# A change to a kernel

A Trainium2 kernel in Tile for eight cores. Each change is traced through the code before it is run; then its result is given, and at the end why.

## The inputs

From the reference program:

~~~python
kernel_name = 'mk_prb_d1_jaxref_r4_564115'
~~~

The reference program's inputs, by name, type and shape, before any split over the cores:

~~~text
L0_attn_x: bfloat16 [8, 1024, 256]
L0_attn_Wq: bfloat16 [256, 256]
L0_attn_bq: bfloat16 [256]
L0_attn_Wk: bfloat16 [256, 256]
L0_attn_bk: bfloat16 [256]
L0_attn_Wv: bfloat16 [256, 256]
L0_attn_bv: bfloat16 [256]
L0_attn_Wo: bfloat16 [256, 256]
L0_attn_bo: bfloat16 [256]
L0_attn_g1: bfloat16 [256]
L0_attn_b1: bfloat16 [256]
L0_attn_W1: bfloat16 [256, 1024]
L0_attn_c1: bfloat16 [1024]
L0_attn_W2: bfloat16 [1024, 256]
L0_attn_c2: bfloat16 [256]
L0_attn_g2: bfloat16 [256]
L0_attn_b2: bfloat16 [256]
L0_ffn_gate_w: bfloat16 [8, 256]
L0_ffn_expert_w: bfloat16 [8, 256, 256]
~~~

## The kernel

This version passes the check below.

~~~python
import ml_dtypes
import numpy as np
from concourse import bass, mybir
from concourse.libnrt import (
    PhysicalAddress,
    get_dma_mask_from_physical,
    logical_to_physical_core_id,
)
BF = mybir.dt.bfloat16
F32 = mybir.dt.float32
I32 = mybir.dt.int32
U32 = mybir.dt.uint32
ALU = mybir.AluOpType
ACTF = mybir.ActivationFunctionType
AX = mybir.AxisListType
S, D, H, HD, FFN, E, NT = 1024, 256, 16, 16, 1024, 8, 8
WIN = 160
PAD = 64
EPS = 1e-5
RANGE = 60
PRO = (64, 0)
def input_shard_spec():
    return {"L0_attn_x": (("core_a", "core_b", "hbm"), None, None)}
def _tables(nc):
    p = np.arange(128)[:, None]
    c = np.arange(32)[None, :]
    first = np.zeros((128, 128), np.float32)
    first[0] = 1.0
    tab = np.concatenate(
        [
            np.eye(128),
            c >= p % 32,
            c <= p % 32,
            first,
            np.broadcast_to(E - np.arange(E), (128, E)),
            (p % 64) // 16 == np.arange(4)[None, :],
            p < np.arange(128)[None, :],
            np.ones((128, 128)),
            np.broadcast_to(128 * np.arange(8), (128, 8)),
            np.broadcast_to(128 * np.tril(np.ones((8, 8)), -1).reshape(-1), (128, 64)),
            np.broadcast_to(np.arange(16), (128, 16)),
        ],
        axis=1,
    )
    return nc.inline_tensor(tab.astype(ml_dtypes.bfloat16), name="tab")
def _band(nc):
    d = np.arange(640)[None, :] - 256 - np.arange(128)[:, None]
    return nc.inline_tensor(np.where(np.abs(d) <= 64, 0.0, -1e30).astype(ml_dtypes.bfloat16), name="band")
def kernel(tc, ins, outs):
    nc = tc.nc
    out = outs[0]
    x = ins["L0_attn_x"]
    V, A, P, PE, SP = nc.vector, nc.scalar, nc.gpsimd, nc.tensor, nc.sync
    from contextlib import ExitStack
    es = ExitStack()
    with es:
        cp = es.enter_context(tc.sbuf_pool(name="const", bufs=1))
        wk = es.enter_context(tc.sbuf_pool(name="work", bufs=3))
        ps_s = es.enter_context(tc.psum_pool(name="ps_s", bufs=2))
        ps_m = es.enter_context(tc.psum_pool(name="ps_m", bufs=2))
        ps_av = es.enter_context(tc.psum_pool(name="ps_av", bufs=2))
        ET = mybir.EngineType
        es_ms = ExitStack()
        es_ms.enter_context(tc.manual_schedule(engines={ET.Pool, ET.SP, ET.PE}))
        def ct(shape, dt, name):
            return cp.tile(shape, dt, name=name)
        def zero(eng, ap):
            eng.memset(ap.bitcast(F32), 0.0)
        xt = ct([128, NT, D], BF, "xt")
        xv = x[:, :, :].rearrange("o (t p) d -> p (o t) d", p=128)
        tab = ct([128, 676], BF, "tabb")
        A.dma_start(out=tab[:], in_=_tables(nc)[:, :])
        for c in range(4):
            SP.dma_start(out=xt[:, 2 * c : 2 * c + 2, :], in_=xv[:, 2 * c : 2 * c + 2, :])
        def load_w(name, kt, n, eng):
            t = ct([128, kt, n], BF, name)
            eng.dma_start(out=t[:], in_=ins[name][:, :].rearrange("(k p) n -> p k n", p=128))
            return t
        ident = tab[:, 0:128]
        tri = tab[:, 128:192].rearrange("p (a c) -> p a c", a=2)
        firstrow = tab[:, 192:320]
        etab = tab[:, 320:328]
        upper = tab[:, 332:460]
        ones = tab[:, 460:588]
        thr = tab[:, 588:596]
        below = tab[:, 596:660].rearrange("p (e f) -> p e f", f=E)
        slot = tab[:, 660:676]
        Wk = load_w("L0_attn_Wk", 2, D, A)
        Wq = load_w("L0_attn_Wq", 2, D, A)
        Wv = load_w("L0_attn_Wv", 2, D, SP)
        def load_pp(name, k):
            t = ct([128, k], BF, name + "_b")
            SP.dma_start(out=t[:], in_=ins[name][:].rearrange("(k p) -> p k", p=128))
            return t
        def load_bc(name):
            t = ct([128, D], BF, name + "_r")
            SP.dma_start(out=t[:], in_=ins[name][:].partition_broadcast(128))
            return t
        def load_row(name):
            t = ct([1, D], BF, name + "_r")
            SP.dma_start(out=t[:], in_=ins[name][:].unsqueeze(0))
            return t
        bqb = load_pp("L0_attn_bq", 2)
        Wo = load_w("L0_attn_Wo", 2, D, SP)
        bvb = load_pp("L0_attn_bv", 2)
        bo = load_row("L0_attn_bo")
        gw = ct([E, D], BF, "gw")
        SP.dma_start(out=gw[:], in_=ins["L0_ffn_gate_w"][:, :])
        ew = ct([128, E, 2, D], BF, "ew")
        ewv = ins["L0_ffn_expert_w"][:, :, :].rearrange("e (f p) h -> p e f h", p=128)
        for c in range(2):
            SP.dma_start(out=ew[:, 4 * c : 4 * c + 4], in_=ewv[:, 4 * c : 4 * c + 4])
        W1 = load_w("L0_attn_W1", 2, FFN, SP)
        b1b = load_pp("L0_attn_b1", 2)
        g1b = load_pp("L0_attn_g1", 2)
        c1b = load_pp("L0_attn_c1", 8)
        c2 = load_row("L0_attn_c2")
        b1r = load_row("L0_attn_b1")
        b2 = load_bc("L0_attn_b2")
        g2 = load_bc("L0_attn_g2")
        W2 = load_w("L0_attn_W2", 8, D, SP)
        kx = ct([128, 2, 2, 16, 4, 32], BF, "kx")
        vs = ct([128, 4, NT, 4, 17], BF, "vs")
        vbdf = [ct([128, 4352], BF, f"vbd{hf}") for hf in range(2)]
        vbd = [v[:].rearrange("p (i s t g d) -> p i s t g d", i=4, s=4, t=4, g=4) for v in vbdf]
        qT = ct([128, 2, S + 2 * PAD], BF, "qT")
        nhalf = ct([128, 8], F32, "nhalf")
        epst = ct([128, 1], F32, "epst")
        sel = ct([128, 4], F32, "sel")
        bq = ct([128, 2], F32, "bq")
        g1 = ct([128, 2], F32, "g1")
        c1 = ct([128, 8], F32, "c1")
        xn = ct([128, NT, D], BF, "xn")
        xnT = ct([128, 2, S], BF, "xnT")
        es_at = ExitStack()
        atp = es_at.enter_context(tc.sbuf_pool(name="attn", bufs=1))
        NPT = 4
        PT = [atp.tile([128, 2, 4, 576], BF, name=f"PT{i}") for i in range(NPT)]
        wz = ct([128, 512], BF, "wz")
        zero(V, wz[:])
        P.memset(epst[:], EPS)
        P.memset(nhalf[:], -0.5)
        dummy = ct([128, 4], F32, "dummy")
        A.activation(dummy[:, 0:1], epst[:], ACTF.Sqrt)
        zero(P, qT[:, :, 0:PAD])
        zero(P, qT[:, :, PAD + S :])
        zero(P, vbdf[0][:])
        P.memset(vs[:, :, :, :, 16:17], 1.0)
        P.tensor_copy(sel[:], tab[:, 328:332])
        zero(P, vbdf[1][:])
        P.tensor_copy(bq[:], bqb[:])
        for t in PT:
            zero(P, t[:, 0, :, 0:64])
            zero(P, t[:, 0, :, 224:352])
            zero(P, t[:, 1, :, 160:288])
            zero(P, t[:, 1, :, 448:512])
        P.tensor_copy(g1[:], g1b[:])
        P.tensor_copy(c1[:], c1b[:])
        cb1 = ct([128, D], BF, "cb1")
        zero(P, cb1[:])
        P.tensor_tensor(out=cb1[0:1, :], in0=c2[:], in1=b1r[:], op=ALU.add)
        NJ = 15
        xs = nc.dram_tensor("xs", [NJ * 128, D], BF)
        ys = nc.dram_tensor("ys", [NJ * 128, D], BF)
        SP.dma_start(out=xs[:, :].rearrange("(j p) d -> p j d", p=128),
                     in_=wz[:, 0:D].unsqueeze(1).to_broadcast([128, NJ, D]))
        wps = ps_av.tile([128, 512], F32, name="av")
        for n in range(26):
            PE.matmul(wps[:], lhsT=wz[:, 0:128], rhs=wz[:], start=True, stop=True)
        mv0 = [wk.tile([128, 2, 2], F32, name=f"mv0{c}") for c in range(4)]
        sds = {}
        def ln0_stats(c):
            for j in range(2):
                st = wk.tile([128, 6], F32, name="st0")
                V.bn_stats(out=st[:], in_=xt[:, 2 * c + j, :])
                V.bn_aggr(out=mv0[c][:, j, :], in_=st[:])
            sds[c] = wk.tile([128, 2], F32, name="sd")
            A.activation(sds[c][:], mv0[c][:, :, 1], ACTF.Sqrt, bias=epst[:])
            if c == 3:
                A.activation(dummy[:, 2:4], sds[c][:], ACTF.Exp, scale=-1.0)
        def ln0_apply(c):
            V.reciprocal(out=mv0[c][:, :, 1], in_=sds[c][:])
            tp = ps_m.tile([128, 2, 256], BF, name="mm")
            for j in range(2):
                t = 2 * c + j
                V.tensor_scalar(
                    out=xn[:, t, :], in0=xt[:, t, :], scalar1=mv0[c][:, j, 0:1], scalar2=mv0[c][:, j, 1:2],
                    op0=ALU.subtract, op1=ALU.mult,
                )
                for k in range(2):
                    PE.transpose(
                        tp[:, k, 128 * j : 128 * j + 128],
                        xn[:, t, 128 * k : 128 * k + 128], ident,
                    )
            A.copy(xnT[:, :, 256 * c : 256 * c + 256], tp[:])
        def proj(hf, pts=(0, 1)):
            cs = slice(512 * hf, 512 * hf + 512)
            for pt in pts:
                pk = ps_s.tile([128, 2, 512], F32, name="s")
                for w, W in enumerate((Wk, Wq)):
                    for k in range(2):
                        PE.matmul(pk[:, w], lhsT=W[:, k, 128 * pt : 128 * pt + 128],
                                  rhs=xnT[:, k, cs], start=k == 0, stop=k == 1)
                kT = wk.tile([128, 16, 32], BF, name="kT")
                A.copy(kT[:].rearrange("p b j -> p (b j)"), pk[:, 0])
                for i in range(4):
                    V.tensor_scalar_mul(kx[:, hf, pt, :, i, :], kT[:], sel[:, i : i + 1])
                qo = qT[:, pt, PAD + 512 * hf : PAD + 512 * hf + 512]
                A.activation(qo, pk[:, 1], ACTF.Identity, bias=bq[:, pt : pt + 1])
        def vproj(t):
            pv = ps_av.tile([128, 4, 4, 16], F32, name="av")
            for k in range(2):
                PE.matmul(pv[:], lhsT=xnT[:, k, 128 * t : 128 * t + 128],
                          rhs=Wv[:, k, :].rearrange("p (g i d) -> p i g d", g=4, i=4),
                          start=k == 0, stop=k == 1)
            if t % 2:
                A.copy(vs[:, :, t, :, 0:16], pv[:])
            else:
                V.tensor_copy(vs[:, :, t, :, 0:16], pv[:])
        vdram = [nc.dram_tensor(f"vdram{hf}", [128, 1088], BF) for hf in range(2)]
        def vspread(hf):
            ts = slice(4 * hf, 4 * hf + 4)
            SP.dma_start(out=vdram[hf].rearrange("p (i t n) -> p i t n", i=4, t=4),
                         in_=vs[:, :, ts].rearrange("p i t g d -> p i t (g d)"))
            for i in range(4):
                SP.dma_start(
                    out=vbd[hf][32 * i : 32 * i + 32, i].rearrange("j s t g d -> j s (t g d)"),
                    in_=vdram[hf].rearrange("(s j) (i n) -> j i s n", s=4, i=4)[:, i])
        gT = ct([128, 2, E], BF, "gT")
        oh = ct([128, NT + 1, E], BF, "oh")
        P.memset(oh[:, NT, :], 0.0)
        posi = ct([128, NT], U32, "posi")
        tei = ct([1, 16], I32, "tei")
        xsb = ct([128, NJ, D], BF, "xsb")
        def gate_transpose():
            gp = ps_m.tile([128, 2, E], BF, name="mm")
            for k in range(2):
                PE.transpose(gp[:, k, :], gw[:, 128 * k : 128 * k + 128], ident[0:E, 0:E])
            A.copy(gT[:], gp[:])
        def gate_scores():
            sc = ps_m.tile([128, NT, E], F32, name="mm")
            for t in range(NT):
                for k in range(2):
                    PE.matmul(sc[:, t, :], lhsT=xnT[:, k, 128 * t : 128 * t + 128], rhs=gT[:, k, :],
                              start=k == 0, stop=k == 1)
            scs = wk.tile([128, NT, E], F32, name="scs")
            V.tensor_copy(scs[:], sc[:])
            mx = wk.tile([128, NT], F32, name="mx")
            V.tensor_reduce(out=mx[:], in_=scs[:], axis=AX.X, op=ALU.max)
            eq = wk.tile([128, NT, E], F32, name="eq")
            eb = etab.unsqueeze(1).to_broadcast([128, NT, E])
            V.tensor_tensor(out=eq[:], in0=scs[:], in1=mx[:].unsqueeze(2).to_broadcast([128, NT, E]), op=ALU.is_ge)
            V.tensor_tensor(out=eq[:], in0=eq[:], in1=eb, op=ALU.mult)
            code = wk.tile([128, NT], F32, name="code")
            V.tensor_reduce(out=code[:], in_=eq[:], axis=AX.X, op=ALU.max)
            V.tensor_tensor(out=oh[:, 0:NT, :], in0=code[:].unsqueeze(2).to_broadcast([128, NT, E]), in1=eb, op=ALU.is_equal)
        def gate_sort():
            rk = ps_m.tile([128, NT + 1, E], F32, name="mm")
            PE.matmul(rk[:], lhsT=upper, rhs=oh[:], start=True, stop=False)
            for t in range(NT):
                PE.matmul(rk[:, t + 1 :, :], lhsT=ones, rhs=oh[:, t : t + 1, :].to_broadcast([128, NT - t, E]),
                          start=False, stop=t == NT - 1)
            rks = wk.tile([128, NT + 1, E], F32, name="rks")
            V.tensor_copy(rks[:], rk[:])
            w = wk.tile([128, 16, E], F32, name="gw0")
            tl = wk.tile([128, E], F32, name="tl")
            V.tensor_tensor(out=w[:, 0:E, :], in0=rks[:, NT, :].unsqueeze(2).to_broadcast([128, E, 8]),
                            in1=thr.unsqueeze(1).to_broadcast([128, E, 8]), op=ALU.is_gt)
            V.tensor_reduce(out=tl[:], in_=w[:, 0:E, :], axis=AX.X, op=ALU.add)
            bs = wk.tile([128, E], F32, name="bs")
            V.tensor_tensor(out=w[:, 0:E, :], in0=below, in1=tl[:].unsqueeze(1).to_broadcast([128, E, E]), op=ALU.mult)
            V.tensor_reduce(out=bs[:], in_=w[:, 0:E, :], axis=AX.X, op=ALU.add)
            po = wk.tile([128, NT, E], F32, name="po")
            V.tensor_tensor(out=po[:], in0=rks[:, 0:NT, :], in1=bs[:].unsqueeze(1).to_broadcast([128, NT, E]), op=ALU.add)
            V.tensor_tensor(out=po[:], in0=po[:], in1=oh[:, 0:NT, :], op=ALU.mult)
            pos = wk.tile([128, NT], F32, name="pos")
            V.tensor_reduce(out=pos[:], in_=po[:], axis=AX.X, op=ALU.add)
            V.tensor_copy(posi[:], pos[:])
            sent = []
            for t in range(NT):
                d = P.indirect_dma_start(
                    out=xs[:, :], out_offset=bass.IndirectOffsetOnAxis(ap=posi[:, t : t + 1], axis=0),
                    in_=xn[:, t, :], in_offset=None)
                for o in sent:
                    tc.declare_no_dep(d.ins, o.ins, reason="distinct rows")
                sent.append(d)
            en = wk.tile([1, E], F32, name="en")
            V.tensor_single_scalar(en[:], bs[0:1, :], 1.0 / 128.0, op=ALU.mult)
            V.tensor_tensor(out=en[:], in0=en[:], in1=tl[0:1, :], op=ALU.add)
            V.tensor_tensor(out=w[0:1], in0=slot[0:1, :].unsqueeze(2).to_broadcast([1, 16, E]),
                            in1=en[:].unsqueeze(1).to_broadcast([1, 16, E]), op=ALU.is_ge)
            te = wk.tile([1, 16], F32, name="te")
            V.tensor_reduce(out=te[:], in_=w[0:1], axis=AX.X, op=ALU.add)
            V.tensor_single_scalar(te[:], te[:], float(E - 1), op=ALU.min)
            V.tensor_copy(tei[:], te[:])
        def load_sorted():
            for h in range(2):
                js = slice(8 * h, min(8 * h + 8, NJ))
                SP.dma_start(out=xsb[:, js, :], in_=xs[:, :].rearrange("(j p) d -> p j d", p=128)[:, js])
        weT = ct([128, E, 2, D], BF, "weT")
        xnb = ct([128, NT, D], BF, "xnb")
        base = ct([128, NT, D], BF, "base")
        c1f = ct([128, 8], F32, "c1f")
        W1g = ct([128, 2, FFN], BF, "W1g")
        dg1 = ct([128, 2, 128], BF, "dg1")
        def fold_wo():
            ro = wk.tile([128, D], BF, name="ro")
            rp = ps_m.tile([128, D], F32, name="mm")
            for k in range(2):
                PE.matmul(rp[:], lhsT=bvb[:, k : k + 1].to_broadcast([128, 128]), rhs=Wo[:, k, :],
                          start=k == 0, stop=False)
            PE.matmul(rp[:], lhsT=firstrow[0:1, :], rhs=bo[:], start=False, stop=True)
            A.copy(ro[:], rp[:])
            V.tensor_tensor(out=xnb[:], in0=xn[:], in1=ro[:].unsqueeze(1).to_broadcast([128, NT, D]), op=ALU.add)
        def fold_w1():
            c1p = ps_m.tile([128, 8], F32, name="mm")
            for f in range(8):
                for k in range(2):
                    PE.matmul(c1p[:, f : f + 1], lhsT=W1[:, k, 128 * f : 128 * f + 128], rhs=b1b[:, k : k + 1],
                              start=k == 0, stop=k == 1)
            V.tensor_tensor(out=c1f[:], in0=c1p[:], in1=c1[:], op=ALU.add)
            for k in range(2):
                V.tensor_scalar_mul(W1g[:, k, :], W1[:, k, :], g1[:, k : k + 1])
                V.tensor_scalar_mul(dg1[:, k, :], ident, g1[:, k : k + 1])
        def we_transpose(e):
            tp = ps_m.tile([128, 2, D], BF, name="mm")
            for k in range(2):
                for f in range(2):
                    PE.transpose(tp[:, k, 128 * f : 128 * f + 128], ew[:, e, f, 128 * k : 128 * k + 128], ident)
            if e % 2:
                A.copy(weT[:, e], tp[:])
            else:
                V.tensor_copy(weT[:, e], tp[:])
        def base_part(c):
            ts = slice(2 * c, 2 * c + 2)
            P.tensor_tensor(out=base[:, ts], in0=xn[:, ts], in1=xt[:, ts], op=ALU.add)
        n1T = ct([128, 2, S], BF, "n1T")
        rec = ct([128, NT, H], F32, "rec")
        obs, ots, us, mvs = {}, {}, {}, {}
        def pwin(tb, pr):
            return PT[tb % NPT][:, pr].rearrange("p g (k c) -> p g k c", c=288)[:, :, :, PRO[pr] : PRO[pr] + WIN]
        def scores(tb, pr, pt):
            v = pwin(tb, pr)
            sp = ps_s.tile([128, 2, 512], F32, name="s")
            for kk in range(2):
                kb = 4 * tb + 2 * pr + kk
                w0 = 32 * kb
                for rr in range(2):
                    PE.matmul(
                        sp[:, rr, WIN * kk : WIN * kk + WIN],
                        lhsT=kx[64 * rr : 64 * rr + 64, kb // 16, pt, kb % 16].rearrange("p i j -> p (i j)"),
                        rhs=qT[64 * rr : 64 * rr + 64, pt, w0 : w0 + WIN],
                        start=True, stop=True,
                    )
            A.activation(v[:, 2 * pt : 2 * pt + 2],
                         sp[:, :, 0 : 2 * WIN].rearrange("p r (k c) -> p r k c", c=WIN),
                         ACTF.Exp, scale=0.25)
        def mask(tb, pr):
            v = pwin(tb, pr)
            for a in range(2):
                (P if a and tb > 3 else V).tensor_tensor(
                    out=v[:, :, :, 128 * a : 128 * a + 32], in0=v[:, :, :, 128 * a : 128 * a + 32],
                    in1=tri[:, a, :].unsqueeze(1).unsqueeze(1).to_broadcast([128, 4, 2, 32]), op=ALU.mult)
        def attend(t, g, av):
            kbs = list(range(max(0, 4 * t - 2), min(31, 4 * t + 5) + 1))
            for n, kb in enumerate(kbs):
                tb, kk = kb // 4, kb % 4
                half = t - (tb - 1 if kk < 2 else tb)
                c0 = 256 * (kk % 2) + 128 * half
                PE.matmul(av[:, g], lhsT=PT[tb % NPT][:, kk // 2, g, c0 : c0 + 128],
                          rhs=vbd[kb // 16][:, :, kb % 4, kb // 4 % 4, g, :], start=n == 0, stop=n == len(kbs) - 1)
        def norm(t, av):
            avv = av[:].rearrange("p g i d -> p (g i) d")
            V.reciprocal(out=rec[:, t, :].unsqueeze(2), in_=avv[:, :, 16:17])
            obs[t] = wk.tile([128, H, HD], BF, name="ob")
            V.tensor_tensor(out=obs[t][:], in0=avv[:, :, 0:16],
                            in1=rec[:, t, :].unsqueeze(2).to_broadcast([128, H, HD]), op=ALU.mult)
        def o_transpose(t):
            tp = ps_m.tile([128, 2, 128], BF, name="mm")
            ob = obs[t][:].rearrange("p h d -> p (h d)")
            for k in range(2):
                PE.transpose(tp[:, k, :], ob[:, 128 * k : 128 * k + 128], ident)
            ots[t] = wk.tile([128, 2, 128], BF, name="OT")
            if t < 5:
                A.copy(ots[t][:], tp[:])
            else:
                V.tensor_copy(ots[t][:], tp[:])
        def o_proj(t):
            pa = ps_m.tile([128, D], F32, name="mm")
            for k in range(2):
                PE.matmul(pa[:], lhsT=ots[t][:, k, :], rhs=Wo[:, k, :], start=k == 0, stop=k == 1)
            us[t] = wk.tile([128, D], F32, name="u")
            V.tensor_tensor(out=us[t][:], in0=pa[:], in1=xnb[:, t, :], op=ALU.add)
            st = wk.tile([128, 6], F32, name="st1")
            mvs[t] = wk.tile([128, 2], F32, name="mv1")
            V.bn_stats(out=st[:], in_=us[t][:])
            V.bn_aggr(out=mvs[t][:], in_=st[:])
            V.tensor_scalar_add(mvs[t][:, 1:2], mvs[t][:, 1:2], EPS)
            P.tensor_tensor(out=mvs[t][:, 1:2], in0=mvs[t][:, 1:2], in1=nhalf[:, 0:1], op=ALU.pow)
        n1s = {}
        def ln1(t):
            n1s[t] = wk.tile([128, D], BF, name="n1")
            V.tensor_scalar(out=n1s[t][:], in0=us[t][:], scalar1=mvs[t][:, 0:1], scalar2=mvs[t][:, 1:2],
                            op0=ALU.subtract, op1=ALU.mult)
        def n1_transpose(t):
            th = ps_m.tile([128, 2, 128], BF, name="mm")
            for k in range(2):
                PE.transpose(th[:, k, :], n1s[t][:, 128 * k : 128 * k + 128], ident)
            if t < 4:
                A.copy(n1T[:, :, 128 * t : 128 * t + 128], th[:])
            else:
                V.tensor_copy(n1T[:, :, 128 * t : 128 * t + 128], th[:])
        moe = ct([128, NT, D], BF, "moe")
        ysb = ct([128, NJ, D], BF, "ysb")
        xsTs = {}
        regs = []
        def load_experts():
            _, vals = nc.values_load_multi_w_load_instructions(
                tei[0:1, 0:NJ], engines=[mybir.EngineType.PE], min_val=0, max_val=E - 1,
                skip_runtime_bounds_check_because="clamped to E - 1 above, and a sum of 0/1 flags is not negative")
            regs.extend(vals)
        def job_transpose(p):
            n = min(2, NJ - 2 * p)
            tp = ps_m.tile([128, 2, 2, 128], BF, name="mm")
            for q in range(n):
                for k in range(2):
                    PE.transpose(tp[:, q, k, :], xsb[:, 2 * p + q, 128 * k : 128 * k + 128], ident)
            xsTs[p] = wk.tile([128, 2, 2, 128], BF, name="xsT")
            A.copy(xsTs[p][:, 0:n], tp[:, 0:n])
        def job_matmul(p):
            n = min(2, NJ - 2 * p)
            pm = ps_m.tile([128, 2, D], F32, name="mm")
            for q in range(n):
                for k in range(2):
                    PE.matmul(pm[:, q], lhsT=xsTs[p][:, q, k, :], rhs=weT[:, bass.ds(regs[2 * p + q], 1), k, :],
                              start=k == 0, stop=k == 1)
            V.tensor_tensor(out=ysb[:, 2 * p : 2 * p + n, :], in0=pm[:, 0:n],
                            in1=b2[:].unsqueeze(1).to_broadcast([128, n, D]), op=ALU.add)
            if p in (3, 7):
                js = slice(8 * (p // 4), 2 * p + n)
                SP.dma_start(out=ys[:, :].rearrange("(j p) d -> p j d", p=128)[:, js], in_=ysb[:, js])
        def expert_gather(t):
            P.indirect_dma_start(
                out=moe[:, t, :], out_offset=None,
                in_=ys[:, :], in_offset=bass.IndirectOffsetOnAxis(ap=posi[:, t : t + 1], axis=0))
        ln0_stats(0)
        ln0_stats(1)
        ln0_apply(0)
        ln0_stats(2)
        ln0_apply(1)
        ln0_stats(3)
        ln0_apply(2)
        ln0_apply(3)
        for c in range(4):
            base_part(c)
        gate_transpose()
        for t in range(4):
            vproj(t)
        vspread(0)
        proj(0)
        gate_scores()
        vproj(4)
        scores(0, 0, 0)
        vproj(5)
        vproj(6)
        scores(0, 0, 1)
        mask(0, 0)
        vproj(7)
        vspread(1)
        scores(0, 1, 0)
        gate_sort()
        load_sorted()
        scores(0, 1, 1)
        mask(0, 1)
        proj(1, [0])
        scores(1, 0, 0)
        fold_wo()
        scores(1, 0, 1)
        mask(1, 0)
        proj(1, [1])
        scores(1, 1, 0)
        we_transpose(0)
        scores(1, 1, 1)
        mask(1, 1)
        jobs = list(range(8))
        pend = []
        def job_step():
            if jobs:
                j = jobs.pop(0)
                job_transpose(j)
                pend.append(j)
            if len(pend) > 1 or (pend and not jobs):
                job_matmul(pend.pop(0))
        okc = ct([128, NT], F32, "okc")
        flag = ct([1, 1], I32, "flag")
        def guard_tile(t):
            lo = wk.tile([128, H], F32, name="lo")
            V.tensor_single_scalar(lo[:], rec[:, t, :], 2.0**-RANGE, op=ALU.is_ge)
            V.scalar_tensor_tensor(out=lo[:], in0=rec[:, t, :], scalar=2.0**RANGE, in1=lo[:],
                                   op0=ALU.is_le, op1=ALU.mult)
            V.tensor_reduce(out=okc[:, t : t + 1], in_=lo[:], axis=AX.X, op=ALU.add)
        def guard_flag():
            okb = wk.tile([128, NT], BF, name="okb")
            V.tensor_copy(okb[:], okc[:])
            cnt = ps_m.tile([1, NT], F32, name="mm")
            PE.matmul(cnt[:], lhsT=ones[:, 0:1], rhs=okb[:], start=True, stop=True)
            cs = wk.tile([1, 1], F32, name="cs")
            V.tensor_reduce(out=cs[:], in_=cnt[:], axis=AX.X, op=ALU.add)
            V.tensor_copy(flag[:], cs[:])
        band = _band(nc)
        GT = ct([128, 4, 8, 256], BF, "GT")
        def ffn1(c, f2s=range(4)):
            for f2 in f2s:
                pf = ps_s.tile([128, 2, 512], F32, name="s")
                for w in range(2):
                    f = 2 * f2 + w
                    for k in range(2):
                        PE.matmul(pf[:, w, 0:256], lhsT=W1g[:, k, 128 * f : 128 * f + 128],
                                  rhs=n1T[:, k, 256 * c : 256 * c + 256], start=k == 0, stop=k == 1)
                for w in range(2):
                    f = 2 * f2 + w
                    A.activation(GT[:, c, f, :], pf[:, w, 0:256], ACTF.Gelu_apprx_tanh, bias=c1f[:, f : f + 1])
        def safe_attention(chunks):
            with tc.sbuf_pool(name="safe", bufs=1) as sf:
                ef = ew[:].rearrange("p e f h -> p (e f h)")
                bc = ef[:, 0:768].bitcast(F32)
                u = ef[:, 768:1280].bitcast(F32)
                kc = ef[:, 1280:1664].rearrange("p (c b j) -> p c b j", c=3, b=4)
                qc = ef[:, 1664:1792]
                ob = ef[:, 1792:2048].rearrange("p (g i d) -> p g i d", g=4, i=4)
                oT = ef[:, 2048:2304].rearrange("p (k q) -> p k q", k=2)
                n1 = ef[:, 2304:2560]
                n1c = ef[:, 2560:3072].rearrange("p (k q) -> p k q", k=2)
                w1c = ef[:, 3072:3328].rearrange("p (k q) -> p k q", k=2)
                xf = xsb[:].rearrange("p j d -> p (j d)")
                sc = xf[:, 0:1536].bitcast(F32).rearrange("p (r n) -> p r n", r=2)
                pb = xf[:, 1536:2304].rearrange("p (r n) -> p r n", r=2)
                pT = xf[:, 2304:3072].rearrange("p (r n) -> p r n", r=2)
                bias = xf[:, 3072:3712]
                A.dma_start(out=bias, in_=band[:, :])
                vc = sf.tile([128, 3, 2, 17], BF, name="vc")
                mx = sf.tile([128, 2], F32, name="smx")
                rc = sf.tile([128, 2], F32, name="rc")
                st = sf.tile([128, 6], F32, name="sst")
                mv = sf.tile([128, 2], F32, name="smv")
                def bound(v, hi):
                    return v.with_bounds(min_val=0, max_val=hi)
                with tc.For_i(0, NT, 1) as t:
                    T0 = bound(t - ((t + 7) >> 3) - ((t + 1) >> 3), NT - 3)
                    V.tensor_copy(bc, bias[:, bass.ds(bound((T0 - t) * 128 + 256, 256), 384)])
                    with tc.For_i(0, 8, 1) as n:
                        pt, i = bound(n >> 2, 1), bound(n % 4, 3)
                        V.tensor_copy(qc, qT[:, bass.ds(pt, 1), bass.ds(t * 128 + PAD, 128)]
                                      .rearrange("p o q -> p (o q)"))
                        for c in range(3):
                            Tc = T0 + c
                            V.tensor_copy(kc[:, c], kx[:, bass.ds(bound(Tc >> 2, 1), 1), bass.ds(pt, 1),
                                                       bass.ds(bound((Tc % 4) * 4, 12), 4), bass.ds(i, 1), :]
                                          .rearrange("p a b k i j -> p (a b k) (i j)"))
                        V.tensor_copy(vc[:], vs[:, bass.ds(i, 1), bass.ds(T0, 3), bass.ds(bound(pt * 2, 2), 2), :]
                                      .rearrange("p o t g d -> p (o t) g d"))
                        sp = ps_s.tile([128, 2, 512], F32, name="s")
                        for rr in range(2):
                            rows = slice(64 * rr, 64 * rr + 64)
                            PE.matmul(sp[:, rr, 0:384], lhsT=qc[rows], rhs=kc[rows], start=True, stop=True)
                        V.scalar_tensor_tensor(out=sc, in0=sp[:, :, 0:384], scalar=0.25,
                                               in1=bc.unsqueeze(1).to_broadcast([128, 2, 384]),
                                               op0=ALU.mult, op1=ALU.add)
                        V.tensor_reduce(out=mx[:], in_=sc, axis=AX.X, op=ALU.max)
                        V.tensor_tensor(out=sc, in0=sc,
                                        in1=mx[:].unsqueeze(2).to_broadcast([128, 2, 384]), op=ALU.subtract)
                        A.activation(pb, sc, ACTF.Exp)
                        tp = ps_m.tile([128, 2, 384], BF, name="mm")
                        for rr in range(2):
                            for c in range(3):
                                cs = slice(128 * c, 128 * c + 128)
                                PE.transpose(tp[:, rr, cs], pb[:, rr, cs], ident)
                        V.tensor_copy(pT, tp[:])
                        av = ps_av.tile([128, 2, 17], F32, name="av")
                        for rr in range(2):
                            for c in range(3):
                                PE.matmul(av[:, rr], lhsT=pT[:, rr, 128 * c : 128 * c + 128],
                                          rhs=vc[:, c, rr, :], start=c == 0, stop=c == 2)
                        V.reciprocal(out=rc[:].unsqueeze(2), in_=av[:, :, 16:17])
                        V.tensor_tensor(out=ob[:, bass.ds(bound(pt * 2, 2), 2), bass.ds(i, 1), :]
                                        .rearrange("p g o d -> p g (o d)"), in0=av[:, :, 0:16],
                                        in1=rc[:].unsqueeze(2).to_broadcast([128, 2, HD]), op=ALU.mult)
                    tp = ps_m.tile([128, 2, 128], BF, name="mm")
                    obf = ob.rearrange("p g i d -> p (g i d)")
                    for k in range(2):
                        PE.transpose(tp[:, k, :], obf[:, 128 * k : 128 * k + 128], ident)
                    V.tensor_copy(oT, tp[:])
                    pa = ps_m.tile([128, D], F32, name="mm")
                    for k in range(2):
                        PE.matmul(pa[:], lhsT=oT[:, k, :], rhs=Wo[:, k, :], start=k == 0, stop=k == 1)
                    V.tensor_tensor(out=u, in0=pa[:], in1=xnb[:, bass.ds(t, 1), :].rearrange("p o d -> p (o d)"), op=ALU.add)
                    V.bn_stats(out=st[:], in_=u)
                    V.bn_aggr(out=mv[:], in_=st[:])
                    V.tensor_scalar_add(mv[:, 1:2], mv[:, 1:2], EPS)
                    P.tensor_tensor(out=mv[:, 1:2], in0=mv[:, 1:2], in1=nhalf[:, 0:1], op=ALU.pow)
                    V.tensor_scalar(out=n1, in0=u, scalar1=mv[:, 0:1], scalar2=mv[:, 1:2],
                                    op0=ALU.subtract, op1=ALU.mult)
                    th = ps_m.tile([128, 2, 128], BF, name="mm")
                    for k in range(2):
                        PE.transpose(th[:, k, :], n1[:, 128 * k : 128 * k + 128], ident)
                    V.tensor_copy(n1T[:, :, bass.ds(t * 128, 128)], th[:])
                if chunks:
                    b1c = sf.tile([128, 1], F32, name="b1c")
                    with tc.For_i(0, 8 * chunks, 1) as n:
                        c, f = bound(n >> 3, chunks - 1), bound(n % 8, 7)
                        V.tensor_copy(n1c, n1T[:, :, bass.ds(bound(c * 256, 256 * chunks - 256), 256)])
                        V.tensor_copy(w1c, W1g[:, :, bass.ds(bound(f * 128, 896), 128)])
                        V.tensor_copy(b1c[:], c1f[:, bass.ds(f, 1)])
                        pf = ps_m.tile([128, 256], F32, name="mm")
                        for k in range(2):
                            PE.matmul(pf[:], lhsT=w1c[:, k, :], rhs=n1c[:, k], start=k == 0, stop=k == 1)
                        A.activation(GT[:, bass.ds(c, 1), bass.ds(f, 1), :].rearrange("p a b n -> p (a b n)"), pf[:],
                                     ACTF.Gelu_apprx_tanh, bias=b1c[:])
        fin = ct([128, NT, D], BF, "fin")
        def rest_of(t):
            P.tensor_tensor(out=base[:, t, :], in0=base[:, t, :], in1=moe[:, t, :], op=ALU.add)
        parts = [[0, 1], [2, 3], [4, 5], [6], [7]]
        mv2, cs2 = {}, {}
        p2s = {}
        def ffn2_mm(c):
            for t in parts[c]:
                if c in (1, 3, 4):
                    p2 = ps_av.tile([128, D], F32, name="av")
                else:
                    p2 = ps_m.tile([128, D], F32, name="mm")
                p2s[t] = p2
                PE.matmul(p2[:], lhsT=firstrow, rhs=cb1[:], start=True, stop=False)
                for k in range(2):
                    PE.matmul(p2[:, 128 * k : 128 * k + 128], lhsT=n1T[:, k, 128 * t : 128 * t + 128],
                              rhs=dg1[:, k, :], start=False, stop=False)
                for f in range(8):
                    PE.matmul(p2[:], lhsT=GT[:, t // 2, f, 128 * (t % 2) : 128 * (t % 2) + 128], rhs=W2[:, f, :],
                              start=False, stop=f == 7)
        def on_act(c, j):
            return (j == 1 and c in (1, 2)) or c == 3
        def ffn2_stat(c, j):
            t = parts[c][j]
            if j == 0:
                mv2[c] = wk.tile([128, 2, 2], F32, name="mv2")
                cs2[c] = []
            mv = mv2[c]
            st = wk.tile([128, 6], F32, name="st2")
            V.bn_stats(out=st[:], in_=p2s[t][:])
            V.bn_aggr(out=mv[:, j, :], in_=st[:])
            V.tensor_scalar_add(mv[:, j, 1:2], mv[:, j, 1:2], EPS)
            if on_act(c, j):
                cs2[c].append(None)
                return
            cg = wk.tile([128, D], BF, name=f"cg{j}")
            V.scalar_tensor_tensor(out=cg[:], in0=p2s[t][:], scalar=mv[:, j, 0:1], in1=g2[:],
                                   op0=ALU.subtract, op1=ALU.mult)
            cs2[c].append(cg)
        def ffn2_pow(c):
            n = len(parts[c])
            P.tensor_tensor(out=mv2[c][:, 0:n, 1], in0=mv2[c][:, 0:n, 1], in1=nhalf[:, 0:n], op=ALU.pow)
        def ffn2_fin(c):
            tiles = parts[c]
            n = len(tiles)
            for j, t in enumerate(tiles):
                if on_act(c, j):
                    mv = mv2[c]
                    nm = wk.tile([128, 1], F32, name="nm")
                    V.scalar_tensor_tensor(out=nm[:], in0=mv[:, j, 0:1], scalar=-1.0, in1=mv[:, j, 1:2],
                                           op0=ALU.mult, op1=ALU.mult)
                    n2 = wk.tile([128, D], BF, name="n2")
                    A.activation(n2[:], p2s[t][:], ACTF.Identity, scale=mv[:, j, 1:2], bias=nm[:])
            for j, t in enumerate(tiles):
                if on_act(c, j):
                    V.tensor_tensor(out=n2[:], in0=n2[:], in1=g2[:], op=ALU.mult)
                    V.tensor_tensor(out=fin[:, t, :], in0=n2[:], in1=base[:, t, :], op=ALU.add)
                    continue
                V.scalar_tensor_tensor(out=fin[:, t, :], in0=cs2[c][j][:], scalar=mv2[c][:, j, 1:2], in1=base[:, t, :],
                                       op0=ALU.mult, op1=ALU.add)
            SP.dma_start(out=out[0].rearrange("(t p) d -> p t d", p=128)[:, tiles[0] : tiles[0] + n],
                         in_=fin[:, tiles[0] : tiles[0] + n])
        def gather(cc, c):
            tiles = parts[c]
            ts = slice(tiles[0], tiles[-1] + 1)
            for arm in tc.SwitchCoreId([mybir.EngineType.Pool, mybir.EngineType.SP], n=256):
                node = arm.logical // 128
                r = arm.logical % 8
                lead = arm.logical % 128 - r
                dst = logical_to_physical_core_id(lead, node, trn_type="TRN2")
                if r == 0:
                    total = 0
                    for q in range(1, 8):
                        src = logical_to_physical_core_id(lead + q, node, trn_type="TRN2")
                        total += bin(get_dma_mask_from_physical(src, dst)).count("1")
                    cc.wait_inc(cc.sems[c], total, acquire=[recv[:, :, ts]])
                    for t in tiles:
                        SP.dma_start(
                            out=out[1:8].rearrange("q (t p) d -> p t q d", p=128)[:, t],
                            in_=recv[:, 1:8, t])
                else:
                    pa = PhysicalAddress.from_phys(dst)
                    mask = get_dma_mask_from_physical(arm.pa.phys, dst)
                    cc.remote_dma(
                        recv[:, r, ts], fin[:, ts],
                        remote_sem=cc.sems[c], pid=pa.pnc, routing_id=pa.rid, dma_engine_mask=mask)
        fill = []
        def filler(n=1):
            for _ in range(n):
                if fill:
                    fill.pop(0)()
        def step(t):
            if t < NT:
                av = ps_av.tile([128, 4, 4, 17], F32, name="av")
            if t == 3:
                load_experts()
            if 2 <= t:
                ln1(t - 2)
            for q in range(4):
                if t + 2 < NT:
                    scores(t + 2, q // 2, q % 2)
                    if q % 2:
                        mask(t + 2, q // 2)
                if t < NT:
                    attend(t, q, av)
                if q == 1 and 1 <= t <= NT:
                    o_transpose(t - 1)
                if q == 2 and 1 <= t <= NT:
                    o_proj(t - 1)
                filler()
                if q == 2:
                    for g in {6: (0, 1, 2), 7: (3, 4)}.get(t, ()):
                        expert_gather(g)
            if 2 <= t:
                n1_transpose(t - 2)
            if t < NT:
                norm(t, av)
                guard_tile(t)
        def ffn1_part(c, f2):
            return lambda: ffn1(c, [f2])
        for t in range(6):
            if t == 0:
                fill += [lambda e=e: we_transpose(e) for e in range(1, 8)] + [fold_w1]
            if t == 3:
                fill += [job_step] * 9
            step(t)
        assert not fill, len(fill)
        fill += [ffn1_part(c, f2) for c in range(2) for f2 in range(4)]
        step(6)
        step(7)
        es_at.close()
        recv = es.enter_context(tc.sbuf_pool(name="late", bufs=1)).tile([128, 8, NT, D], BF, name="recv")
        with tc.collective(replica_groups=[list(range(8))], shared_outs=[recv[:]], sems=len(parts)) as cc:
            cc.wait_entry_barrier(synchronizes=[recv[:]])
            for t in range(5, 7):
                expert_gather(t)
            fill += [ffn1_part(2, f2) for f2 in range(4)]
            filler()
            o_transpose(7)
            ln1(6)
            filler()
            n1_transpose(6)
            o_proj(7)
            filler()
            guard_flag()
            expert_gather(7)
            ln1(7)
            filler()
            n1_transpose(7)
            good = nc.values_load(flag[0:1, 0:1], min_val=0, max_val=S * H,
                                  skip_runtime_bounds_check_because="a sum of S * H flags that are 0 or 1")
            with tc.If(good < S * H):
                safe_attention(3)
            for t in range(NT):
                rest_of(t)
            es_ms.close()
            with tc.manual_schedule(engines={ET.Pool, ET.SP, ET.PE, ET.Activation, ET.DVE}):
                ffn2_mm(0)
                ffn1(3, [0, 1])
                ffn2_mm(1)
                ffn1(3, [2, 3])
                ffn2_mm(2)
                ffn2_mm(3)
                ffn2_mm(4)
                ffn2_stat(0, 0)
                ffn2_stat(0, 1)
                ffn2_pow(0)
                ffn2_fin(0)
                gather(cc, 0)
                ffn2_stat(1, 0)
                ffn2_stat(1, 1)
                ffn2_pow(1)
                ffn2_fin(1)
                gather(cc, 1)
                ffn2_stat(2, 0)
                ffn2_stat(2, 1)
                ffn2_pow(2)
                ffn2_stat(3, 0)
                ffn2_fin(2)
                ffn2_pow(3)
                gather(cc, 2)
                ffn2_stat(4, 0)
                ffn2_fin(3)
                ffn2_pow(4)
                gather(cc, 3)
                ffn2_fin(4)
                gather(cc, 4)
~~~

## The check

Each version is built for the chip and then run in the instruction-level simulator with its race detector on. The run must end, and the outputs must be finite and agree with the reference within bounds. A version can fail by a data race, a semaphore race, a deadlock, NaN or inf, wrong values, a read of memory that it has not written, or a refusal by the build. The simulator fills memory that was never written with NaN and refuses most reads of bytes that still belong to an earlier tile. Tile gives a tile its slot at its first write; tiles of one tag take their slots in the order in which the code first writes them, while other ready work may be reordered; a deadlock over slots is found when the kernel is built.

## Change 1, to the kernel above

~~~diff
--- before.py
+++ after.py
@@ -624,10 +624,12 @@
         p2s = {}
         def ffn2_mm(c):
             for t in parts[c]:
-                if c in (1, 3, 4):
+                if c in (0, 2):
                     p2 = ps_av.tile([128, D], F32, name="av")
+                elif c in (1, 4):
+                    p2 = ps_m.tile([128, D], F32, name="mm")
                 else:
-                    p2 = ps_m.tile([128, D], F32, name="mm")
+                    p2 = ps_s.tile([128, D], F32, name="s")
                 p2s[t] = p2
                 PE.matmul(p2[:], lhsT=firstrow, rhs=cb1[:], start=True, stop=False)
                 for k in range(2):
@@ -636,6 +638,21 @@
                 for f in range(8):
                     PE.matmul(p2[:], lhsT=GT[:, t // 2, f, 128 * (t % 2) : 128 * (t % 2) + 128], rhs=W2[:, f, :],
                               start=False, stop=f == 7)
+        def ffn2_redo(tiles):
+            with tc.sbuf_pool(name="redo", bufs=1) as sf:
+                ef = ew[:].rearrange("p e f h -> p (e f h)")
+                gc, wc = ef[:, 3328:3584], ef[:, 3584:3840]
+                for t in tiles:
+                    PE.matmul(p2s[t][:], lhsT=firstrow, rhs=cb1[:], start=True, stop=False)
+                    for k in range(2):
+                        PE.matmul(p2s[t][:, 128 * k : 128 * k + 128], lhsT=n1T[:, k, 128 * t : 128 * t + 128],
+                                  rhs=dg1[:, k, :], start=False, stop=False)
+                with tc.For_i(0, 8, 1) as n:
+                    f = n.with_bounds(min_val=0, max_val=7)
+                    V.tensor_copy(gc, GT[:, 0, bass.ds(f, 1), :].rearrange("p b n -> p (b n)"))
+                    V.tensor_copy(wc, W2[:, bass.ds(f, 1), :].rearrange("p b n -> p (b n)"))
+                    for t in tiles:
+                        PE.matmul(p2s[t][:], lhsT=gc[:, 128 * t : 128 * t + 128], rhs=wc, start=False, stop=True)
         def on_act(c, j):
             return (j == 1 and c in (1, 2)) or c == 3
         def ffn2_stat(c, j):
@@ -750,30 +767,27 @@
         recv = es.enter_context(tc.sbuf_pool(name="late", bufs=1)).tile([128, 8, NT, D], BF, name="recv")
         with tc.collective(replica_groups=[list(range(8))], shared_outs=[recv[:]], sems=len(parts)) as cc:
             cc.wait_entry_barrier(synchronizes=[recv[:]])
-            for t in range(5, 7):
-                expert_gather(t)
             fill += [ffn1_part(2, f2) for f2 in range(4)]
             filler()
             o_transpose(7)
             ln1(6)
             filler()
+            o_proj(7)
+            expert_gather(5)
             n1_transpose(6)
-            o_proj(7)
             filler()
             guard_flag()
-            expert_gather(7)
+            filler()
             ln1(7)
-            filler()
+            ffn2_mm(0)
             n1_transpose(7)
             good = nc.values_load(flag[0:1, 0:1], min_val=0, max_val=S * H,
                                   skip_runtime_bounds_check_because="a sum of S * H flags that are 0 or 1")
             with tc.If(good < S * H):
                 safe_attention(3)
-            for t in range(NT):
-                rest_of(t)
+                ffn2_redo(parts[0])
             es_ms.close()
             with tc.manual_schedule(engines={ET.Pool, ET.SP, ET.PE, ET.Activation, ET.DVE}):
-                ffn2_mm(0)
                 ffn1(3, [0, 1])
                 ffn2_mm(1)
                 ffn1(3, [2, 3])
@@ -782,9 +796,15 @@
                 ffn2_mm(4)
                 ffn2_stat(0, 0)
                 ffn2_stat(0, 1)
+                rest_of(0)
+                rest_of(1)
                 ffn2_pow(0)
                 ffn2_fin(0)
                 gather(cc, 0)
+                for t in range(6, 8):
+                    expert_gather(t)
+                for t in range(2, 8):
+                    rest_of(t)
                 ffn2_stat(1, 0)
                 ffn2_stat(1, 1)
                 ffn2_pow(1)
~~~

### Trace

1. The diff, hunk by hunk.
   - `ffn2_mm`: parts 0 and 2 move to `ps_av` tag "av", parts 1 and 4 to `ps_m` tag "mm", and part 3 to `ps_s` tag "s".
   - New `ffn2_redo(tiles)`: rewrites `p2s[0]` and `p2s[1]`, using columns 3328:3840 of `ew` as staging for `GT` and `W2` slices, in an 8-trip `For_i`.
   - Tail: `expert_gather(5)` comes later. `o_proj(7)` precedes `n1_transpose(6)`. The fillers shift. `ffn2_mm(0)` moves ahead of the `If`. `ffn2_redo(parts[0])` follows `safe_attention(3)` inside the `If`. The `rest_of` loop leaves its place.
   - Final schedule: `rest_of(0)` and `rest_of(1)` sit before `ffn2_pow(0)`. Gathers 6 and 7 and `rest_of(2..7)` follow `gather(cc, 0)`.

2. PSUM totals. "s" is sized by `[128, 2, 512]` F32, which is 4 KiB or 2 banks, times 2 slots = 4 banks. "mm" at 2 KiB is 2 banks. "av" is 2 banks. That makes 8 of 8. The new `[128, D]` F32 tile under "s" is 1 KiB and fits within the 4 KiB slot, so no bank is added.

3. Fillers: four `ffn1_part(2, f2)` entries are pushed. The new text calls `filler()` after the push, after `ln1(6)`, after `n1_transpose(6)`, and after `guard_flag()`: four calls, so chunk 2 of `GT` is fully written. `ffn1` for chunk 2 reads `n1T` columns 512:768, which are tiles 4 and 5. `n1_transpose(4)` and `n1_transpose(5)` ran in `step(6)` and `step(7)`, ahead of it.

4. Does the early `ffn2_mm(0)` read written data? For t = 0 and 1 it reads `n1T` columns 0:256, `GT[:, 0]`, `dg1`, `W2` and `cb1`. The chunk 0 parts of `ffn1` were queued in `fill` before `step(6)`. That list holds 8 entries and steps 6 and 7 call `filler()` 4 times each, so all 8 are drained. The data exists.

5. Who holds the "av" slots when the `If` begins? `step(7)` allocates `av` and `norm(7, av)` reads it last, so both slots come free. Then `ffn2_mm(0)` runs `for t in parts[0]` with `parts[0] = [0, 1]`.
   - t = 0: `p2 = ps_av.tile([128, D], F32, name="av")`, first written by `PE.matmul(p2[:], lhsT=firstrow, ...)`, takes one slot.
   - t = 1: the same statement takes the other slot.
   With `bufs=2`, the tag is full.

6. When do those two slots return? `p2s[0]` is read by `ffn2_stat(0, 0)`: `V.bn_stats(out=st[:], in_=p2s[t][:])` and the `cg` `scalar_tensor_tensor`. `p2s[1]` is read likewise by `ffn2_stat(0, 1)`. Both calls stand in the final schedule, after the `If`. `ffn2_redo(parts[0])` also writes both tiles at the end of the `If` body. So neither tile can be released before the body ends.

7. Does the body of the `If` need an "av" slot? `safe_attention(3)` is unchanged, and inside its inner `For_i(0, 8, 1)` it has `av = ps_av.tile([128, 2, 17], F32, name="av")`. It is first written by `PE.matmul(av[:, rr], lhsT=pT[...], ...)`. This is the same pool and the same name, hence a third live tile of a two-slot tag. Its write is ordered after those of `p2s[0]` and `p2s[1]`.
   - In the earlier version `ffn2_mm(0)` came after the `If`, so this tile found a free slot.
   - Now its slot waits on a release that depends on `ffn2_stat(0, ...)`. Those reads come after the whole block, which contains the waiting write.

8. Could another ordering break the cycle? The `If` is scheduled as a unit, so the statistics cannot slip into it. They must also see the `ffn2_redo` writes, which follow `safe_attention` in that same block. Moving `ffn2_mm(0)` below the `If` is excluded as well, because the redo writes its tiles inside the block and "av" is first written in code order. The dependence is therefore closed: the `av` slot waits on the `p2s` release, the release on the stat reads, the reads on the end of the `If`, and its end on the `av` write. That the fallback is not taken at run time changes nothing, since slots are assigned during the build.

9. The other tags inside the `If`: `sp` uses "s", and `tp`, `pa`, `th` and `pf` use "mm". The preceding users of these are `ffn1`'s `pf`, the transposes and `cnt`, all read before the `If`. Those slots come free, so only "av" is blocked.

10. `ffn2_redo` contents. `ew` holds 8*2*256 = 4096 columns, so 3840 is in range, and `w1c` ends at 3328, so the staging does not overlap it. For trip f = 0, `gc` takes `GT[:, 0, 0]` and `wc` takes `W2[:, 0]`; f = 4 and f = 7 follow the same pattern. The slices `gc[:, 128 * t : ...]` for t = 0 and 1 lie within 256 columns. The first matmul per tile has `start=True` and the rest add. The two tiles are in different banks, so one clear does not touch the other's bits. No separate fault appears in the staging.

11. The final schedule, had it been reached. `ffn2_mm(1)` takes both "mm" slots and `ffn2_mm(2)` takes "av" after `ffn2_stat(0, ...)`. `ffn2_mm(3)` takes "s" after a `GT` activation, and `ffn2_mm(4)` takes "mm" after part 1's tile 2 is read. VectorE reaches `ffn2_stat(0)` and `ffn2_stat(1)` without needing those later tiles, so PE's in-order waits resolve. `rest_of(0)` and `rest_of(1)` need gathers 0 and 1 from step 6. Gathers 6 and 7 precede `rest_of(6)` and `rest_of(7)`, and `base` for tiles 2 and 3 is ready before `ffn2_fin(1)`.

12. Weighing. The only fault found is the exhausted "av" tag of steps 5 to 8, and it holds on every schedule. The forecast is a slot deadlock found when the kernel is built: `safe_attention`'s `av` waits for `p2s[0]`, which is freed only after the `If` that contains that `av`.

Verdict before the run: it deadlocks (chance of passing: 4 in 100).

### Result

The version deadlocked.

~~~text
concourse.bass_interp.DeadlockException: Deadlock detected!
Tile av_1632 (needed by I-1587, BassTileLoopBlock from kernel.py::548) is waiting for a slot of tag 'av' (without tag= or offset=, a tile's tag is its name) of pool 'ps_av' (bufs=2); all of that tag's slots are held by av_1542, av_1554.
If the tiles on a line above must be live at the same time, raise bufs= for their tag or give some of them another tag.
Core 0, ins I-1659, BassTileLoopBlock from kernel.py::609 deadlocked waiting for instruction I-1657, InstTensorCopy from kernel.py::606 to complete in instruction I-1659
Core 0, ins I-1659, BassTileLoopBlock from kernel.py::609 deadlocked waiting for instruction I-1601, BassTileBranchHintPlaceholder from kernel.py::551 to start in instruction I-1659
Core 0, ins I-1659, BassTileLoopBlock from kernel.py::609 deadlocked waiting for instruction I-1590, BassTileBranchHintPlaceholder from kernel.py::548 to start in instruction I-1659
Core 0, ins I-1659, BassTileLoopBlock from kernel.py::609 deadlocked waiting for instruction I-1605, BassTileBranchHintPlaceholder from kernel.py::551 to start in instruction I-1659
Core 0, ins I-1659, BassTileLoopBlock from kernel.py::609 deadlocked waiting for instruction I-1587, BassTileLoopBlock from kernel.py::548 to start in instruction I-1659
~~~

## Trying a fix

Steps 5 to 8 found it. av_1542 and av_1554 are `p2s[0]` and `p2s[1]`; av_1632, needed by loop block I-1587, is `safe_attention`'s `av`. That tile must leave `ps_av`; under "mm" it follows `tp`, already copied to `pT`, and the early `ffn2_mm(0)` stays.

~~~diff
--- before.py
+++ after.py
@@ -577,5 +577,5 @@
                                 PE.transpose(tp[:, rr, cs], pb[:, rr, cs], ident)
                         V.tensor_copy(pT, tp[:])
-                        av = ps_av.tile([128, 2, 17], F32, name="av")
+                        av = ps_m.tile([128, 2, 17], F32, name="mm")
                         for rr in range(2):
                             for c in range(3):
~~~

No tile of "av" is now first written inside the `If`, so the two held slots block nothing there. The "mm" users before the block are all read before it, and `tp` and `av` fit its two slots. The tile is 136 bytes, so PSUM stays at 8 banks. The remaining risk is a fault the deadlock hid, in `ffn2_redo`, its pool without tiles, or the moved gathers. Chance of passing: 83 in 100.

The patched version passed the check.

The run confirms that the patched version builds and passes in the simulator; it was not run on a chip. The patch cures the fault for the check, adds no order that the code shows, and keeps the whole change. "That tile must leave `ps_av`" is too strong: by the code, part 0's two tiles could instead share one two-bank "s" slot, which was not run. Whether the `If` body ran, `ffn2_redo` included, is not shown.

## Why change 1 failed

Tiles that are live together need a slot each, and a tile first written inside a block cannot wait for a release that comes only after the block. The first half comes from the message and the check, the second from the block being scheduled as a unit. Before change 1 the same `av` line was safe, because part 0 used "mm" and `ffn2_mm(0)` came after the `If`.

On a chip. The build stops while the instructions are being ordered, so no program exists and nothing reaches a chip.

The trace in hindsight. The forecast was right, by the right cause. Steps 5 to 7 decided it, and step 8 ruled out a reordering that would break the cycle. Nothing printed shows the remark in step 8 that the fallback is not taken at run time; the argument does not need it. The pass of the patched version supports, in the simulator, the closings on the other tags in step 9 and on the final schedule in step 11. Of the `ffn2_redo` staging in step 10 it shows only that it builds, since the printed result does not say whether the `If` body was executed.

To carry over. When a tile is first written ahead of a conditional block, used inside it as well and last used behind it, it holds its slot through the whole block. At the least, count it against `bufs` together with the tiles of the same pool and tag that are live at once inside the block, even on a fallback path.
